# A change to a kernel

A Trainium2 kernel in raw Bass. Each change is traced through the code before it is run; then its result is given, and at the end why.

## The inputs

The reference program's inputs, by name, type and shape:

~~~text
x: float32 [6250, 128]
src: int32 [100000]
dst: int32 [100000]
edge_weight: float32 [100000]
L0_gnn_W_pre: float32 [128, 128]
L0_gnn_b_pre: float32 [128]
L0_gnn_W_conv: float32 [3, 128, 128]
L0_gnn_b_conv: float32 [3, 128]
L0_gnn_W_upd: float32 [3, 256, 128]
L0_gnn_b_upd: float32 [3, 128]
L1_gnn_W1: float32 [128, 128]
L1_gnn_b1: float32 [128]
L1_gnn_WA: float32 [128, 128]
L1_gnn_WB: float32 [4, 128]
L1_gnn_W2: float32 [128, 256]
L1_gnn_b2: float32 [128]
L2_gnn_W1: float32 [257, 128]
L2_gnn_b1: float32 [128]
L2_gnn_W2: float32 [128, 128]
L2_gnn_b2: float32 [128]
L2_gnn_U1: float32 [256, 128]
L2_gnn_c1: float32 [128]
L2_gnn_U2: float32 [128, 128]
L2_gnn_c2: float32 [128]
L3_gnn_W_msg: float32 [128, 128]
L3_gnn_b_msg: float32 [128]
L3_gnn_W_att: float32 [256, 1]
L3_gnn_b_att: float32 [1]
L3_gnn_W_ih: float32 [384, 128]
L3_gnn_b_ih: float32 [384]
L3_gnn_W_hh: float32 [384, 128]
L3_gnn_b_hh: float32 [384]
L3_gnn_gamma: float32 [128]
L3_gnn_beta: float32 [128]
~~~

## The kernel

This version passes the check below. Parts that the changes do not touch are left out, as marked.

~~~python
import concourse.bass as bass
from concourse import mybir
from contextlib import ExitStack
D = 128
N = 6250
E = 100000
P = 128
BLOCKS = -(-N // P)
NP_ = BLOCKS * P
TILES = -(-E // P)
GROUP = 4
RING = 16
SLOTS = -(-(TILES + BLOCKS - 1) // RING) * RING
SJ = -(-(SLOTS + GROUP) // P)
SPAD = SJ * P
# ... lines 16 to 23 stand in the diff
MIX = 4
BY_V = (0, 2)
LAG_O = 3
# ... lines 27 to 33 stand in the diff
CHUNK = 2048
CUTS = -(-E // CHUNK) - 1
STRIP = 8
KEYS = BLOCKS * STRIP
STRIPS = (NP_ + CUTS) // STRIP + 1
# ... lines 39 to 53 left out
L1, L2 = 0, 1
# ... lines 55 to 65 left out
ROWS = ["pre", "o1", "o2", "msg"]
# ... lines 67 to 85 left out
UNIT = {unit_: u for u, unit_ in enumerate(UNITS)}
def evacs(u):
    return EVAC[:u + 1].count(EVAC[u])
def gnn(nc, io, out):
    fp32, i32, bf16, fp16 = mybir.dt.float32, mybir.dt.int32, mybir.dt.bfloat16, mybir.dt.float16
    DVE = mybir.EngineType.DVE
    ALU, ACT = mybir.AluOpType, mybir.ActivationFunctionType
    ctx = ExitStack()
    with ctx:
        def sb(name, shape, dt=fp32):
            return ctx.enter_context(nc.sbuf_tensor(name, shape, dt))
        def sem(name):
            return ctx.enter_context(nc.semaphore(name))
# ... lines 99 to 102 left out
        tab1 = dram("tab_L1", [NP_, W_L1])
        tab2 = dram("tab_L2", [NP_, D])
# ... lines 105 to 107 left out
        rows_d = dram("rows_d", [2, SPAD, P], bf16)
        w_d = dram("w_d", [9, SPAD, P], bf16)
        c_d = dram("c_d", [3, D], bf16)
        pl = sb("planes", [P, 6, NP_])
        chunk = lambda p, c: pl[:, p, c * CH:(c + 1) * CH]
        block_of = lambda p, b: pl[:, p, b * P:(b + 1) * P]
        rg = sb("rg", [P, 2624])
        ring = rg[:, 0:RING * W_L1].rearrange("p (r w) -> p r w", w=W_L1)
        onehot = sb("onehot", [P, 2, GROUP, P])
# ... lines 117 to 122 stand in the diff
        real_row = sb("real_row", [P, ABUF, P], bf16)
        att = sb("att", [P, BLOCKS, SIDE])
        cbias = sb("cbias", [P, LAYERS])
        dlLT = sb("dlLT", [P, SPAD])
        blk = sb("blk", [1, SPAD], i32)
        cst = sb("cst", [P, 2 * P])
        slot_id = sb("slot_id", [P, SJ])
        matA = sb("matA", [P, len(MATS_A0), D])
# ... lines 131 to 139 left out
        stat = sb("stat", [P, 5, BLOCKS])
# ... lines 141 to 146 left out
        bsi = sb("bsi", [P, SJ], i32)
        ident, iota = cst[:, 0:P], cst[:, P:2 * P]
# ... lines 149 to 152 left out
        over_blocks = lambda name, k: brow[:, ROWS.index(name), :].rearrange("p (o d) -> p o d", o=1).broadcast_to([P, k, D])
        ps = ctx.enter_context(nc.psum_tensor("ps", [P, 8, 512], fp32))
        flat = ps[:, :, :].rearrange("p b n -> p (b n)")
        unit = lambda u, n=CH: flat[:, (u % 4) * 1024:(u % 4) * 1024 + n]
        ld_first, ld_cst, ld_x, ld_wA, ld_wB, ld_misc = (sem(f"ld_{n}") for n in ("first", "cst", "x", "wA", "wB", "misc"))
# ... lines 158 to 160 left out
        tab_written = sem("tab_written")
# ... lines 162 to 167 left out
        dve_setup = sem("dve_setup")
        node_done = sem("node_done")
        out_A, out_V = sem("out_A"), sem("out_V")
# ... lines 171 to 185 left out
        c_in = [sem(f"c_in{b}") for b in range(ABUF)]
        att_ready, prep_ready, adv_done = sem("att_ready"), sem("prep_ready"), sem("adv_done")
        gate_ready, weighted, pair_done = sem("gate_ready"), sem("weighted"), sem("pair_done")
        turn_in, turned = sem("turn_in"), sem("turned")
# ... lines 190 to 195 stand in the diff
        scaled_ready = sem("scaled_ready")
        scaled_by_v = sem("scaled_by_v")
        sig_ready = sem("sig_ready")
        rows_in = [sem(f"rows_in{q}") for q in range(QPL)]
# ... lines 200 to 217 left out
        out_sem = {"A": out_A, "V": out_V}
# ... lines 219 to 224 left out
        def await_unit(eng, name, c):
            eng.wait_ge(node_done, UNIT[name, c] + 1)
        rows_view = lambda p, w=D: pl[:, p, :].rearrange("p (b d) -> p b d", d=w)
        wide = lambda p, w: pl[:, p:p + 2, :].rearrange("p a n -> p (a n)")[:, 0:BLOCKS * w].rearrange("p (b d) -> p b d", d=w)
# ... lines 229 to 241 left out
        upper, ones = (pl[:, 4, 4 * SPAD + k * P:4 * SPAD + (k + 1) * P] for k in range(2))
        cw = scaled[0:1, 0, 0:2 * D].rearrange("p (c d) -> p c d", c=2)
        cpart = scaled[0:1, 1, 0:2 * D].bitcast(bf16).rearrange("p (c d) -> p c d", c=4)[:, 0:3, :]
        mean = scaled[:, 0, 0:BLOCKS * MIX].rearrange("p (b m) -> p b m", m=MIX)
        mrest = scaled[:, 1, 0:BLOCKS * MIX].rearrange("p (b m) -> p b m", m=MIX)
        mpart = scaled[:, 2, 0:BLOCKS * PARTS * MIX // 2].bitcast(bf16).rearrange("p (b k m) -> p b k m", k=PARTS, m=MIX)
# ... lines 248 to 254 stand in the diff
        hb_parts = [pl[:, 5, 0:half].bitcast(bf16), pl[:, 5, half:NP_].bitcast(bf16), pl[:, 3, 0:half].bitcast(bf16)]
        hb_rest = scaled[:, :, :].rearrange("p a n -> p (a n)")[:, 0:2 * CH].rearrange("p (t n) -> p t n", t=2)
        spare = pl[:, 1, 5 * SJ * P:]
        lead = BPAD + 1
# ... lines 259 to 312 left out
        selT = part(3, half, 0, 1).bitcast(bf16).rearrange("p (t n) -> p t n", t=2)
# ... lines 314 to 320 left out
        def used(p, s):
            return s + (CREDIT + p * SLOTS + 1)
        def added(p, s):
            return s + (CREDIT + p * (SLOTS + 1) + 2)
        def selected(p, q):
            return q + (p * (QUADS + 1) - (1 if p > L2 else 0) + 1)
        def steps_at(engine, at, n, top):
            return nc.values_load_multi_w_load_instructions(
                steps[0:1, bass.ds(at, n)], engines=[engine], min_val=0, max_val=top,
# ... lines 330 to 337 stand in the diff
            return q >= lag if isinstance(it, int) else True
        @block.sync
        def _(sp):
            sp.dma_start(fl[:, :, :], io["ends"]).then_inc(ld_first, 16)
            sp.dma_start(cst[:, :], io["cst"][:, 0:2 * P]).then_inc(ld_cst, 16)
            sp.dma_start(pl[:, 4, 4 * SPAD:4 * SPAD + 2 * P], io["cst"][:, 2 * P:4 * P]).then_inc(ld_cst, 16)
            sp.dma_start(slot_id[:, :], io["cst"][:, 4 * P:4 * P + SJ]).then_inc(ld_cst, 16)
            sp.dma_start(iota_s, io["cst"][:, 4 * P + SJ:4 * P + SJ + SPAD]).then_inc(ld_cst, 16)
            sp.dma_start(rows_view(5), io["x"].rearrange("(b p) d -> p b d", p=P)).then_inc(ld_x, 16)
            sp.dma_start(tiles_i[:, 0, :], io["es_ends"]).then_inc(ld_plan, 16)
            sp.dma_start(firsts_i[:, :], io["firsts"].rearrange("(o k) -> o k", o=1).broadcast_to([P, CUTS])).then_inc(ld_plan, 16)
            sp.dma_start(firsts[:, 0, :], io["first_no"].rearrange("(o k) -> o k", o=1).broadcast_to([P, CUTS])).then_inc(ld_plan, 16)
# ... lines 350 to 353 left out
            sp.dma_start(brow[:, :, :], io["brow"].rearrange("(o r) d -> o r d", o=1).broadcast_to([P, len(ROWS), D])).then_inc(ld_misc, 16)
# ... lines 355 to 358 left out
            sp.dma_start(blk_d[:].rearrange("(j q) -> q j", q=P), bsi[:, :], allow_slow_non_contiguous=True).then_inc(st_blk, 16)
            sp.wait_ge(st_blk, 16)
            sp.dma_start(blk[0:1, :], blk_d[:].rearrange("(o s) -> o s", o=1)).then_inc(ld_blk, 16)
            def table(stage, t, plane, w=D):
                both = pl[:, plane:plane + 2, :].rearrange("p a n -> p (a n)")
                for c in range(CHUNKS):
                    await_out(sp, stage, c)
                    sp.dma_start(dram_rows(t)[:, c * CB:(c + 1) * CB, :],
                                 both[:, c * CB * w:(c + 1) * CB * w].rearrange("p (b d) -> p b d", d=w)).then_inc(tab_written, 16)
            def load_rows(it, q):
                sp.wait_ge(run_ready, it * QPL + q + 1)
# ... lines 370 to 372 left out
                sp.dma_start(w9[0:9, q, :], w_d[:, bass.ds(s0, GROUP), :].rearrange("k g e -> k (g e)")).then_inc(rows_in[q], 16)
# ... lines 374 to 378 left out
            await_unit(sp, "t_keys", 4)
# ... lines 380 to 383 left out
            for s in range(BSLOTS):
# ... lines 385 to 388 left out
                sp.dma_start(A_d[:, bass.ds(rows[b], 1), :], strips[:, b:b + 1, :]).then_inc(strip_out[b], 16)
# ... lines 390 to 394 left out
            for n in range(LAYERS * VB):
# ... lines 396 to 401 left out
                sp.dma_start(real_row[:, n % ABUF, :], real_d[u:u + 1, :].broadcast_to([P, P])).then_inc(a_in[n % ABUF], 16)
                sp.dma_start(a_blk[n % ABUF][:, 0:VB_COLS[u]].rearrange("p (g r) k -> p g (r k)", r=STRIP), A_d[:, u * SPB:u * SPB + k, :]).then_inc(a_in[n % ABUF], 16)
            for c in range(CHUNKS):
                sp.wait_ge(elem, c + 1)
                sp.dma_start(dram_rows(x_keep)[:, c * CB:(c + 1) * CB, :], rows_view(2)[:, c * CB:(c + 1) * CB, :]).then_inc(x_moved, 16)
            table("t1", tab1, 3, W_L1)
            sp.wait_ge(x_moved, 16 * CHUNKS)
            for c in range(CHUNKS):
# ... lines 410 to 412 left out
                sp.dma_start(rows_view(1)[:, c * CB:(c + 1) * CB, :], dram_rows(x_keep)[:, c * CB:(c + 1) * CB, :]).then_inc(x_back, 16)
            sp.dma_start(matA[:, 0:len(MATS_A3), :], io["matsA3"]).then_inc(ld_wA, 16)
            table("t2", tab2, 4)
            sp.wait_ge(tab_written, 16 * CHUNKS * (L2 + 1))
# ... lines 417 to 420 left out
            await_unit(sp, "t3", CHUNKS - 1)
            sp.wait_ge(unlooped, LAYERS * VB)
            for q in range(PAIRS):
                for u in (2 * q, 2 * q + 1):
                    if q >= 2:
                        sp.wait_ge(prep_ready, q - 1)
                    sp.dma_start(real_row[:, u % ABUF, :], real_d[u:u + 1, :].broadcast_to([P, P])).then_inc(real_in[u % ABUF], 16)
# ... lines 428 to 432 left out
            for c in range(CHUNKS):
                await_out(sp, "o3", c)
                sp.dma_start(out.rearrange("(b p) d -> p b d", p=P)[:, c * CB:(c + 1) * CB, :], rows_view(1)[:, c * CB:(c + 1) * CB, :]).then_inc(done, 16)
            sp.wait_ge(done, 16 * CHUNKS)
        @block.gpsimd
        def _(pool):
            pool.wait_ge(dve_setup, 9)
            for j in range(SJ):
                pool.indirect_dma_start(got[:, j, :, :].rearrange("p c e -> p (c e)"), None, io["edges"].rearrange("t c e -> t (c e)"),
                                        bass.IndirectOffsetOnAxis(tsi[:, j:j + 1], 0)).then_inc(ld_slots, 16)
# ... lines 443 to 462 stand in the diff
                        pool.wait_ge(pooled, 3 * c + 2)
# ... lines 464 to 470 stand in the diff
        @block.vector
        def _(dve):
            chain = [0]
            def link(ins):
                chain[0] += 1
                ins.then_inc(dve_setup, 1)
                dve.wait_ge(dve_setup, chain[0])
            def statistics(n, xp, c):
# ... lines 479 to 488 left out
                dve.scalar_tensor_tensor(stat[:, 2, k], stat[:, 1, k], 0.25, stat[:, 2, k], ALU.mult, ALU.add).then_inc(sqrt_in, 1)
            def scales(n, c):
                k = slice(c * CB, (c + 1) * CB)
                dve.wait_ge(sqrt_out, CHUNKS * n + c + 1)
                link(dve.reciprocal(stat[:, 4, k], stat[:, 3, k]))
                dve.tensor_tensor(stat[:, 1, k], stat[:, 0, k], stat[:, 4, k], ALU.mult).then_inc(scales_ready, 1)
            def rows_out(stage, c, plane, bias=None):
                await_unit(dve, stage, c)
                src = unit(UNIT[stage, c]).rearrange("p (b d) -> p b d", d=D)
                dst = rows_view(plane)[:, c * CB:(c + 1) * CB, :]
                if bias is None:
# ... lines 500 to 516 stand in the diff
                dve.tensor_tensor(x, x, unit(UNIT[stage, c]).rearrange("p (b d) -> p b d", d=D), ALU.add).then_inc(out_V, 1)
            def add_and_count(n, stage, plane, c):
                add_chunk(stage, plane, c)
                dve.wait_ge(out_V, evacs(UNIT[stage, c]))
                statistics(n, plane, c)
            def bias_x(src, dst, bias, c):
                return dve.tensor_tensor(rows_view(dst)[:, c * CB:(c + 1) * CB, :], rows_view(src)[:, c * CB:(c + 1) * CB, :],
                                         over_blocks(bias, CB), ALU.add)
# ... lines 525 to 531 left out
            await_unit(dve, "off", 0)
            dve.tensor_copy(SM(2), unit(UNIT["off", 0], SJ)).then_inc(out_V, 1)
            dve.wait_ge(out_V, 1)
# ... lines 535 to 539 left out
            await_unit(dve, "slot", 0)
            dve.tensor_copy(small[:, 3:5, :].rearrange("p c j -> p j c"), unit(UNIT["slot", 0], 2 * SJ).rearrange("p (j c) -> p j c", c=2)).then_inc(out_V, 1)
            dve.wait_ge(out_V, 2)
            link(dve.tensor_scalar(SM(5), SM(3), 1.0, None, ALU.subtract))
            link(dve.tensor_copy(tsi[:, :], SM(5)))
            dve.wait_ge(ld_x, 16)
            for c in range(CHUNKS):
                statistics(0, 5, c)
            for c in range(CHUNKS):
                scales(0, c)
            dve.wait_ge(ld_slots, 32 * SJ)
            link(dve.tensor_copy(gotf, got))
# ... lines 552 to 558 stand in the diff
            link(dve.tensor_tensor(eq, dstf, dnextf, ALU.is_equal))
            link(dve.scalar_tensor_tensor(dlLr, eq, FAR, dlr, ALU.mult, ALU.add))
# ... lines 561 to 567 stand in the diff
            link(dve.tensor_copy(wpart[:, 0], got_w))
            link(dve.tensor_tensor(rest, got_w, wpart[:, 0], ALU.subtract))
            link(dve.tensor_copy(wpart[:, 1], rest))
            link(dve.tensor_tensor(rest, rest, wpart[:, 1], ALU.subtract))
            link(dve.tensor_copy(wpart[:, 2], rest))
            dve.wait_ge(ld_misc, 80)
            link(dve.tensor_copy(cpart[:, 0, :], cw[:, 0, :]))
            link(dve.tensor_tensor(cw[:, 1, :], cw[:, 0, :], cpart[:, 0, :], ALU.subtract))
            link(dve.tensor_copy(cpart[:, 1, :], cw[:, 1, :]))
            link(dve.tensor_tensor(cw[:, 1, :], cw[:, 1, :], cpart[:, 1, :], ALU.subtract))
            link(dve.tensor_copy(cpart[:, 2, :], cw[:, 1, :]))
            for s_, n_ in ((mm_done, CREDIT), (acc_done, CREDIT), (run_ready, QPL), (hid_out, QPL),
                           (msg_done, QPL), (msg_out, QPL), (runT_done, QPL), (runT_out, QPL), (maxed, QPL), (evacuated, BANKS)):
# ... lines 581 to 586 stand in the diff
                return dve.tensor_tensor(onehot[:, t % 2], a, b, ALU.is_equal)
            def add_group(p, it, s, bank, ready):
                first = blocks_at(DVE, it * RING + s)
# ... lines 590 to 596 stand in the diff
                planned_so_far[0] += 1
                ins.then_inc(planned, 1)
                dve.wait_ge(planned, planned_so_far[0])
            def over_edges(t):
                return t.rearrange("p (j o) -> p j o", o=1).broadcast_to([P, BJ, ES])
            await_unit(dve, "fold", 0)
            dve.tensor_copy(matA[:, 1:1 + LAYERS, :], unit(UNIT["fold", 0])[:, 0:LAYERS * D].rearrange("p (l d) -> p l d", d=D))
            dve.tensor_tensor(cbias[:, :], unit(UNIT["fold", 0])[:, LAYERS * D:LAYERS * D + LAYERS],
                              cols[:, COLS.index("u0"):COLS.index("u0") + LAYERS], ALU.add).then_inc(out_V, 1)
            dve.wait_ge(st_slots, 16 * 12)
            for c in range(CHUNKS + 1):
                if c < CHUNKS:
# ... lines 609 to 611 left out
                    dve.tensor_tensor(by_block(hb_rest[:, c % 2, :]), by_block(unit(UNIT["q0", c])), q_rows[0][:, c * CB:(c + 1) * CB, 0, :],
                                      ALU.subtract).then_inc(out_V, 1)
                if c >= 1:
                    cut = slice((c - 1) * CB, c * CB)
                    dve.wait_ge(q_mid, c)
                    dve.tensor_tensor(q_rows[0][:, cut, 2, :], by_block(hb_rest[:, (c - 1) % 2, :]), q_rows[0][:, cut, 1, :], ALU.subtract).then_inc(q_low, 1)
# ... lines 618 to 629 left out
            await_unit(dve, "when", 0)
            dve.tensor_copy(when[:, 0:2, :], unit(UNIT["when", 0], 2 * BJ).rearrange("p (n j) -> p n j", n=2)).then_inc(out_V, 1)
            dve.wait_ge(out_V, evacs(UNIT["when", 0]))
# ... lines 633 to 683 left out
            for s in range(BSLOTS):
                if s % HOTS == 0:
                    dve.wait_ge(counted, BANKS + max(s - HOTS, 0))
                    vals = src_val[:, :, s:s + HOTS].rearrange("p (o h) s -> p o h s", o=1).broadcast_to([P, P, 2, HOTS])
                    dve.tensor_tensor(src_hot[:, s // HOTS % 2].rearrange("p n (h s) -> p n h s", h=2), count_up.rearrange("p n (h s) -> p n h s", h=2),
                                      vals, ALU.is_equal).then_inc(src_ready, 1)
# ... lines 690 to 694 left out
            def unloop(n):
# ... lines 696 to 698 left out
                for j in range(2):
                    if 0 <= u - 1 + j < BLOCKS:
                        at = a_blk[b][:, 0:w, u - 1 + j]
# ... lines 702 to 705 left out
            def next_low(l, b):
                n = l * BLOCKS + b
                to = q_rows[(l + 1) % 2][:, b]
# ... lines 709 to 711 left out
                dve.tensor_tensor(next_left[:, b % 2, :], ps_next(b), to[:, 0, :], ALU.subtract).then_inc(next_rest, 1)
                dve.wait_ge(q_mid, CHUNKS + n + 1)
                dve.tensor_tensor(to[:, 2, :], next_left[:, b % 2, :], to[:, 1, :], ALU.subtract).then_inc(q_low, 1)
            for l in range(LAYERS):
                for u in range(VB + 2):
                    n, w = l * VB + u, VB_COLS[min(u, VB - 1)]
                    if u < VB:
# ... lines 719 to 734 left out
                        dve.tensor_tensor(agg_left[0:w, u % 2, :], agg_sum[0:w, u % 2, 0, :], agg_parts[0:w, u % 4, 0, :], ALU.subtract).then_inc(agg_rest, 1)
                        dve.wait_ge(agg_mid, n + 1)
                        dve.tensor_tensor(agg_parts[0:w, u % 4, 2, :], agg_left[0:w, u % 2, :], agg_parts[0:w, u % 4, 1, :], ALU.subtract).then_inc(agg_low, 1)
                    if l < LAYERS - 1 and u >= 3:
                        next_low(l, u - 3)
            for c in range(CHUNKS + 2):
# ... lines 741 to 743 left out
                    dve.wait_ge(ld_x2, 16)
                if c < CHUNKS:
                    add_and_count(1, "rows2", 5, c)
                if c >= 2:
# ... lines 748 to 796 stand in the diff
            link(dve.tensor_tensor(mrest, mrest, mpart[:, :, 1, :], ALU.subtract))
            dve.tensor_copy(mpart[:, :, 2, :], mrest).then_inc(means_ready, 1)
            for c in range(CHUNKS + LAG_O):
                if c < CHUNKS:
                    for m in range(MIX):
                        await_unit(dve, "mix", MIX * c + m)
                        dve.wait_ge(mixed, MIX * c + m + 1)
                        dve.tensor_tensor(chunk(m, c), chunk(m, c), unit(UNIT["mix", MIX * c + m]), ALU.mult).then_inc(out_V, 1)
                k = c - LAG_O
                if k >= 1:
                    dve.wait_ge(out_V, evacs(UNIT["o1", k - 1]))
# ... lines 808 to 811 left out
            dve.wait_ge(out_V, evacs(UNIT["o1", CHUNKS - 1]))
# ... lines 813 to 815 left out
            dve.memset(pl[:, 0, :], 0.0).then_inc(acc_done, 1)
            for c in range(CHUNKS):
                rows_out("t2", c, 4)
            for c in range(CHUNKS + 1):
                if c < CHUNKS:
# ... lines 821 to 824 left out
                    cut = slice(c * CH, (c + 1) * CH)
                    dve.tensor_tensor(hb_rest[:, c % 2, :], unit(u), hb_parts[0][:, cut], ALU.subtract).then_inc(out_V, 1)
                if c >= 1:
                    cut = slice((c - 1) * CH, c * CH)
                    dve.wait_ge(hb_mid, c)
                    dve.tensor_tensor(hb_parts[2][:, cut], hb_rest[:, (c - 1) % 2, :], hb_parts[1][:, cut], ALU.subtract).then_inc(hb_low, 1)
            def transposed_one_hots(it, q):
                dve.wait_ge(mm_done, used(L2, it * RING + q * GROUP - 2 * GROUP + GROUP - 1))
                dve.wait_ge(rows_in[q % QPL], (it + (q // QPL)) * 32 + 32)
                dve.tensor_scalar(selT[:, q % 2, :], rowbc[:, q % QPL, 0, :], slot_id[:, 0:1], None, ALU.is_equal).then_inc(st_ready, 1)
# ... lines 835 to 839 left out
            def max_step(it, q):
                at = LOOPS if isinstance(it, str) else it
# ... lines 842 to 850 left out
                if stages_of(it, q, 2):
                    one_hots(dlLT, q, at * RING + (q - 2) * GROUP).then_inc(sel_ready, 1)
                if stages_of(it, q, 3):
                    add_group(L2, at, (q - 3) * GROUP, 5 + (q - 3) % 2, lambda: dve.wait_ge(maxed, T + (QPL - 2)))
# ... lines 855 to 947 left out
        def _(act):
# ... lines 949 to 958 left out
            def normalise(n, c, xp, yp):
                act.wait_ge(scales_ready, CHUNKS * n + c + 1)
                for b in range(c * CB, (c + 1) * CB):
                    last = act.activation(rows_view(yp)[:, b, :], rows_view(xp)[:, b, :], ACT.Relu,
                                          scale=stat[:, 4, b:b + 1], bias=stat[:, 1, b:b + 1])
# ... lines 964 to 986 left out
            for c in range(CHUNKS + 1):
                if c < CHUNKS:
                    await_unit(act, "q0", c)
                    act.activation(q_rows[0][:, c * CB:(c + 1) * CB, 0, :], by_block(unit(UNIT["q0", c])), ACT.Copy).then_inc(q_top, 1)
                if c >= 1:
                    await_out(act, "q0", c - 1)
                    act.activation(q_rows[0][:, (c - 1) * CB:c * CB, 1, :], by_block(hb_rest[:, (c - 1) % 2, :]), ACT.Copy).then_inc(q_mid, 1)
            act.wait_ge(q_low, CHUNKS)
            act.wait_ge(ld_row, 16)
            for s in range(BSLOTS):
# ... lines 997 to 1001 left out
                act.activation(strips[:, b, :], flat[:, bass.ds(banks[b], KEYS)], ACT.Copy).then_inc(evacuated, 1)
            def next_top(l, b):
                n = l * BLOCKS + b
                to = q_rows[(l + 1) % 2][:, b]
                act.wait_ge(next_done, n + 1)
                act.activation(to[:, 0, :], ps_next(b), ACT.Copy).then_inc(q_top, 1)
                act.wait_ge(next_rest, n + 1)
                act.activation(to[:, 1, :], next_left[:, b % 2, :], ACT.Copy).then_inc(q_mid, 1)
            for l in range(LAYERS):
                for u in range(VB + 2):
                    n, w = l * VB + u, VB_COLS[min(u, VB - 1)]
                    if u < VB:
# ... lines 1014 to 1016 left out
                        act.activation(agg_parts[0:w, u % 4, 0, :], agg_sum[0:w, u % 2, 0, :], ACT.Copy).then_inc(agg_top, 1)
                        act.wait_ge(agg_rest, n + 1)
                        act.activation(agg_parts[0:w, u % 4, 1, :], agg_left[0:w, u % 2, :], ACT.Copy).then_inc(agg_mid, 1)
                    if 2 <= u < BLOCKS + 2:
                        act.wait_ge(new_done, l * BLOCKS + u - 1)
                        act.activation(block_of(2, u - 2), ps_new(u - 2), ACT.Relu, bias=cbias[:, l:l + 1]).then_inc(new_out, 1)
# ... lines 1023 to 1034 left out
                    out_chunk("H", c, chunk(5, c), ACT.Gelu, "g_b1")
                if c >= 1:
                    out_chunk("G", c - 1, chunk(1, c - 1), ACT.Gelu)
            act.wait_ge(elem, CHUNKS + 1)
            await_unit(act, "t1", CHUNKS - 1)
# ... lines 1040 to 1055 stand in the diff
                if c < CHUNKS:
                    for m in range(MIX):
                        act.activation(chunk(m, c), chunk(m, c), ACT.Gelu).then_inc(mixed, 1)
                    if c == 0:
                        for k in range(CHUNKS):
                            out_chunk("meanT", k, meanT[:, k * CH:(k + 1) * CH], ACT.Copy, rows=PARTS * MIX)
# ... lines 1062 to 1073 left out
            for c in range(CHUNKS + 1):
                if c < CHUNKS:
                    await_unit(act, "hb", c)
                    act.activation(hb_parts[0][:, c * CH:(c + 1) * CH], unit(UNIT["hb", c]), ACT.Copy).then_inc(hb_top, 1)
                if c >= 1:
                    await_out(act, "hb", c - 1)
                    act.activation(hb_parts[1][:, (c - 1) * CH:c * CH], hb_rest[:, (c - 1) % 2, :], ACT.Copy).then_inc(hb_mid, 1)
            def max_step(it, q):
                at = LOOPS if isinstance(it, str) else it
                T = at * QPL + q
                if not isinstance(it, str):
                    act.wait_ge(mm_done, used(L2, at * RING + q * GROUP + GROUP - 1))
                    act.wait_ge(msg_done, T + (QPL - 1))
                    act.activation(hidT[:, q % 2, :], ps[:, q % 2, :], ACT.Relu, bias=col("b1_")).then_inc(hid_out, 1)
                if stages_of(it, q, 1):
                    act.wait_ge(msg_done, T + QPL)
                    act.wait_ge(run_ready, T + (QPL - 1))
                    act.activation(msg, ps[:, 3, :], ACT.Identity, bias=col("b2")).then_inc(msg_out, 1)
                if stages_of(it, q, 2):
                    act.wait_ge(runT_done, T + (QPL - 1))
                    act.wait_ge(maxed, T + (QPL - 2))
                    act.activation(runT[:, :, :], ps[:, 4, :].rearrange("p (g n) -> p g n", g=GROUP), ACT.Copy).then_inc(runT_out, 1)
# ... lines 1096 to 1112 left out
            for q in range(PAIRS + 1):
                for k in range(TWOS if q < PAIRS else AT_AGG[1] + 1):
                    if q < PAIRS:
# ... lines 1116 to 1120 left out
                        for j in range(IN_TWO[k]):
                            last = act.activation(gate[:, t % 4, :, :, j], ps_adv(q).rearrange("p (i n) -> p i n", i=2), ACT.Sigmoid,
                                                  bias=att[:, 2 * k + j, 0:1])
# ... lines 1124 to 1137 left out
            for c in range(CHUNKS):
# ... lines 1139 to 1141 left out
                act.activation(chunk(3, c), chunk(3, c), ACT.Tanh, bias=col("in")).then_inc(gated, 1)
# ... lines 1143 to 1145 left out
            for c in range(CHUNKS):
                act.activation(chunk(3, c), chunk(4, c), ACT.Identity, scale=fin[:, 5:6], bias=fin[:, 7:8]).then_inc(gated, 1)
        @block.tensor
        def _(pe):
# ... lines 1150 to 1153 left out
            pe.matmul(unit(u, SJ), ones, SM(1), start=False, stop=True).then_inc(node_done, 1)
# ... lines 1155 to 1168 left out
            def transposed(stage, c, plane, ready):
                transposes(stage, c, plane, ready).then_inc(node_done, 1)
# ... lines 1171 to 1185 left out
            def product(stage, c, terms, ready):
                u = UNIT[stage, c]
                free_banks(pe, u)
                ready()
                for a, z in ((0, 512), (512, CH)):
                    for n, (mat, plane) in enumerate(terms):
                        last = pe.matmul(unit(u)[:, a:z], mat, chunk(plane, c)[:, a:z], start=(n == 0), stop=(n == len(terms) - 1))
                last.then_inc(node_done, 1)
# ... lines 1194 to 1208 stand in the diff
            for name, src, after in (("t_idx", srcf, 10), ("t_dl", dlr, 18), ("t_dlL", dlLr, 18)):
                pe.wait_ge(dve_setup, LN_STEPS + after)
                u = UNIT[name, 0]
                free_banks(pe, u)
                for j in range(SJ):
                    last = pe.transpose(unit(u, SPAD)[:, j * P:(j + 1) * P], src[:, j, :], ident)
# ... lines 1215 to 1240 left out
            pe.transpose(unit(u, P)[0:VB], vrel[:, :], ident).then_inc(node_done, 1)
# ... lines 1242 to 1251 left out
            pe.matmul(ps[:, BANKS - 1, 0:KEYS], no_weights, key_row, start=True, stop=True).then_inc(counted, BANKS)
# ... lines 1253 to 1305 left out
            for name, c in in_steps(L1_IN):
                if name == "H":
                    product(name, c, [(B("W1"), 4)], lambda: await_out(pe, "ln1", c))
                elif name == "G":
                    product(name, c, [(B("WA"), 5)], lambda: await_out(pe, "H", c))
                else:
                    transposes(name, c, 5, lambda: await_out(pe, "G", c))
# ... lines 1313 to 1330 stand in the diff
                u = UNIT["meanT", c]
                free_banks(pe, u)
                for b in range(CB):
                    last = pe.matmul(unit(u)[0:PARTS * MIX, b * P:(b + 1) * P], mpart[:, c * CB + b, :, :].rearrange("p k m -> p (k m)"),
# ... lines 1335 to 1357 left out
            pe.wait_ge(hb_low, CHUNKS)
            pe.wait_ge(ld_blk, 16)
            def max_step(it, q):
                at = LOOPS if isinstance(it, str) else it
# ... lines 1362 to 1368 stand in the diff
                        s = q * GROUP + g
                        to = ps[:, q % 2, g * P:(g + 1) * P]
# ... lines 1371 to 1377 stand in the diff
                    pe.wait_ge(hid_out, T + QPL)
                    pe.wait_ge(msg_out, T + (QPL - 1))
                    pe.matmul(ps[:, 3, :], B("W2"), hidT[:, (q - 1) % 2, :], start=True, stop=True).then_inc(msg_done, 1)
                if stages_of(it, q, 3):
                    pe.wait_ge(runT_out, T + (QPL - 2))
                    pe.wait_ge(sel_ready, selected(L2, T - 3))
                    pe.wait_ge(acc_done, added(L2, at * RING + (q - 5) * GROUP + GROUP - 1))
# ... lines 1385 to 1401 left out
            for name, c in in_steps(L2_OUT):
                if name == "u":
                    product(name, c, [(B("U1h"), 2), (B("U1a"), 0)], lambda: pe.wait_ge(acc_done, added(L2, SLOTS - 1)))
# ... lines 1405 to 1464 left out
def lay_out(inputs):
# ... lines 1466 to 1471 left out
    dst = np.concatenate([g["dst"], np.full(pad, NP_ - 1, i32)])
    src = np.concatenate([g["src"], np.zeros(pad, i32)])
    far = np.full(1, -1, i32)
# ... lines 1475 to 1525 left out
~~~

## The check

Each version is built for the chip and then run in the instruction-level simulator with its race detector on. The run must end, and the outputs must be finite and agree with the reference within bounds. A version can fail by a data race, a semaphore race, a deadlock, NaN or inf, wrong values, a read of memory that it has not written, or a refusal by the build. The simulator fills memory that was never written with NaN and refuses most reads of bytes that still belong to an earlier tile. The race detector takes semaphore waits and drains, with what follows from them, as order. Queue order serves between TensorE's matmuls and transposes, except in the row-tile case below; on another engine it does not order a compute instruction's write after an earlier compute instruction's read, whatever the distance. It also counts as data races, when nothing orders them, two engines on one PSUM bank and 32-partition quadrant, reads included; two matmuls from different row tiles of one tiling mode into one bank and quadrant; and two Pool instructions in which different Q7 cores both read or both write the same 16 partitions, the cores being counted from each operand's start partition. A wait on an engine's compute instruction covers its earlier compute instructions. Most reads of SBUF or PSUM bytes last written under another tensor's name are refused, padding included.

## Change 1, to the kernel above

~~~diff
--- before.py
+++ after.py
@@ -16,8 +16,12 @@
 TPAD = SJ * P
 QUADS = SLOTS // GROUP
 QPL = RING // GROUP
+MIX_RING = 2 * RING
+MIX_QPL = MIX_RING // GROUP
 CREDIT = RING + GROUP
 LOOPS = SLOTS // RING
+MIX_LOOPS = SLOTS // MIX_RING
+SUM_W = 16
 CB = 7
 CH = CB * P
 CHUNKS = BLOCKS // CB
@@ -27,7 +31,9 @@
 PARTS = 3
 LAYERS = 3
 LN_STEPS = 4 * CHUNKS
-W_L1 = D + 2 * MIX
+W_L1 = D + MIX + 8
+SIDES = 3 * MIX + 1
+SIDE_AT = 2 * (D + MIX)
 SIDE = 4
 ES = 256
 ES_TILES = -(-E // ES)
@@ -117,6 +123,7 @@
         scaled = sb("scaled", [P, 4, MIX * P])
         idxT = sb("idxT", [P, SPAD], i32)
         dlT = sb("dlT", [P, SPAD])
+        iota_b = sb("iota_b", [P, P], bf16)
         firsts = sb("firsts", [P, 2, CUTS])
         firsts_i = sb("firsts_i", [P, CUTS], i32)
         vrel = sb("vrel", [P, VB])
@@ -190,6 +197,7 @@
         split_step, split_done, folded, agg_out = sem("split_step"), sem("split_done"), sem("folded"), sem("agg_out")
         sqrt_in, sqrt_out = sem("sqrt_in"), sem("sqrt_out")
         gathered = [sem(f"gathered{q}") for q in range(QPL)]
+        mix_rows_in = [sem(f"mix_rows_in{q}") for q in range(MIX_QPL)]
         sel_ready = sem("sel_ready")
         mm_done = sem("mm_done")
         acc_done = sem("acc_done")
@@ -248,7 +256,13 @@
         ident_b = scaled[:, 3, 0:P // 2].bitcast(bf16)
         pick_b = scaled[0:PARTS * MIX, 3, P // 2:P // 2 + MIX * P // 2].bitcast(bf16).rearrange("p (m n) -> p m n", m=MIX)
         meanT = pl[0:PARTS * MIX, 4, 0:NP_ // 2].bitcast(bf16)
-        sums = pl[:, 4, :].rearrange("p (b n) -> p b n", n=P)
+        sums = pl[:, 4, 0:BLOCKS * SUM_W].rearrange("p (b n) -> p b n", n=SUM_W)
+        far = pl[:, 4, BLOCKS * SUM_W:BLOCKS * SUM_W + (MIX_RING - RING) * W_L1].rearrange("p (r w) -> p r w", w=W_L1)
+        mix_row = [ring[:, s, :] for s in range(RING)] + [far[:, s, :] for s in range(MIX_RING - RING)]
+        hot_b = onehot[:, :, :, :].rearrange("p a g n -> p (a g n)")[:, 0:GROUP * P].bitcast(bf16).rearrange("p (a g n) -> p a g n", a=2, g=GROUP)
+        dlT_b = dlT[:, 0:SPAD // 2].bitcast(bf16)
+        side_parts = pl[:, 3:5, :].rearrange("p a n -> p (a n)")[:, 0:BLOCKS * W_L1].bitcast(bf16).rearrange("p (b d) -> p b d", d=2 * W_L1)[:, :, SIDE_AT:]
+        side_rest = scaled[:, 1, 0:BLOCKS * MIX].rearrange("p (b m) -> p b m", m=MIX)
         SM = lambda i: small[:, i, :]
         srcf, dstf, dprevf, dnextf = (gotf[:, :, c, :] for c in range(4))
         half = NP_ // 2
@@ -330,8 +344,10 @@
                 skip_runtime_bounds_check_because="the set-up takes banks modulo their number, and rows from the strips and the dummies")[1]
         def blocks_at(engine, slot):
             return nc.values_load_multi_w_load_instructions(
-                blk[0:1, bass.ds(slot, GROUP)], engines=[engine], min_val=0, max_val=NP_ - P,
+                blk[0:1, bass.ds(slot, GROUP)], engines=[engine], min_val=0, max_val=BLOCKS - 1,
                 skip_runtime_bounds_check_because="the set-up clamps them")[1]
+        def block_at(plane, b):
+            return plane.rearrange("p (b n) -> p b n", n=P)[:, bass.ds(b, 1), :].rearrange("p o n -> p (o n)")
         def stages_of(it, q, lag):
             if isinstance(it, str):
                 return q < lag
@@ -443,20 +459,30 @@
             for j in range(SJ):
                 pool.indirect_dma_start(got_w[:, j, :], None, io["weights"],
                                         bass.IndirectOffsetOnAxis(tsi[:, j:j + 1], 0)).then_inc(ld_slots, 16)
-            def gather(p, table, width):
-                pool.wait_ge(tab_written, 16 * CHUNKS * (p + 1))
+            def gather_mix():
+                pool.wait_ge(tab_written, 16 * CHUNKS * (L1 + 1))
+                for t in range(QUADS):
+                    j = t % MIX_QPL
+                    if t >= MIX_QPL:
+                        pool.wait_ge(mm_done, used(L1, t * GROUP + GROUP - 1 - MIX_RING))
+                    for g in range(GROUP):
+                        at = t * GROUP + g
+                        pool.indirect_dma_start(mix_row[j * GROUP + g], None, tab1[:, :],
+                                                bass.IndirectOffsetOnAxis(idxT[:, at:at + 1], 0)).then_inc(mix_rows_in[j], 16)
+            def gather_max():
+                pool.wait_ge(tab_written, 16 * CHUNKS * (L2 + 1))
                 for t in range(QUADS):
                     q = t % QPL
-                    pool.wait_ge(mm_done, used(p, t * GROUP + GROUP - 1 - RING))
+                    pool.wait_ge(mm_done, used(L2, t * GROUP + GROUP - 1 - RING))
                     for g in range(GROUP):
                         at = t * GROUP + g
-                        pool.indirect_dma_start(ring[:, q * GROUP + g, 0:width], None, table[:, :],
+                        pool.indirect_dma_start(ring[:, q * GROUP + g, 0:D], None, tab2[:, :],
                                                 bass.IndirectOffsetOnAxis(idxT[:, at:at + 1], 0)).then_inc(gathered[q], 16)
             pool.wait_ge(planned, PLAN_TILES)
             for j in range(BJ):
                 pool.indirect_dma_start(got2[:, j, :, :].rearrange("p c e -> p (c e)"), None, io["pairs"],
                                         bass.IndirectOffsetOnAxis(when_i[:, 0, j:j + 1], 0)).then_inc(ld_pairs, 16)
-            gather(L1, tab1, W_L1)
+            gather_mix()
             for c in range(CHUNKS):
                 for n, (a, b, m) in enumerate(((0, 1, 1), (2, 3, 3), (0, 2, None))):
                     if m is None:
@@ -464,7 +490,7 @@
                     else:
                         await_out(pool, "mix", MIX * c + m)
                     pool.tensor_tensor(chunk(a, c), chunk(a, c), chunk(b, c), ALU.add).then_inc(pooled, 1)
-            gather(L2, tab2, D)
+            gather_max()
             for c in range(CHUNKS):
                 pool.wait_ge(gated, c + 1)
                 pool.tensor_tensor(chunk(4, c), chunk(2, c), chunk(3, c), ALU.subtract).then_inc(pooled, 1)
@@ -500,17 +526,17 @@
                     dve.tensor_copy(dst, src).then_inc(out_V, 1)
                 else:
                     dve.tensor_tensor(dst, src, over_blocks(bias, CB), ALU.add).then_inc(out_V, 1)
-            def wide_out(stage, c, plane, w, bias):
-                both = wide(plane, w)
-                await_unit(dve, stage, c)
-                src = unit(UNIT[stage, c], CH).rearrange("p (b d) -> p b d", d=D)
-                dst = both[:, c * CB:(c + 1) * CB, 0:D]
-                if bias is None:
-                    dve.tensor_copy(dst, src)
-                else:
-                    dve.tensor_tensor(dst, src, over_blocks(bias, CB), ALU.add)
-                dve.tensor_copy(both[:, c * CB:(c + 1) * CB, D:D + 4],
-                                unit(UNIT[stage, c], CH + 4 * CB)[:, CH:].rearrange("p (b d) -> p b d", d=4)).then_inc(out_V, 1)
+            def mix_table(c):
+                both = wide(3, W_L1)
+                k = slice(c * CB, (c + 1) * CB)
+                await_unit(dve, "t1", c)
+                dve.tensor_copy(both[:, k, 0:D], unit(UNIT["t1", c], CH).rearrange("p (b d) -> p b d", d=D))
+                mixers = unit(UNIT["t1", c], CH + MIX * CB)[:, CH:].rearrange("p (b m) -> p b m", m=MIX)
+                dve.tensor_copy(both[:, k, D:D + MIX], mixers)
+                link(dve.tensor_copy(side_parts[:, k, 0:MIX], mixers))
+                link(dve.tensor_tensor(side_rest[:, k, :], mixers, side_parts[:, k, 0:MIX], ALU.subtract))
+                link(dve.tensor_copy(side_parts[:, k, MIX:2 * MIX], side_rest[:, k, :]))
+                dve.tensor_tensor(side_parts[:, k, 2 * MIX:3 * MIX], side_rest[:, k, :], side_parts[:, k, MIX:2 * MIX], ALU.subtract).then_inc(out_V, 1)
             def add_chunk(stage, plane, c):
                 await_unit(dve, stage, c)
                 x = rows_view(plane)[:, c * CB:(c + 1) * CB, :]
@@ -552,7 +578,7 @@
             link(dve.tensor_scalar(bsi[:, :], got[:, :, 1, P - 1], 7, None, ALU.arith_shift_right))
             link(dve.tensor_tensor(SM(6), SM(4), bsi[:, :], ALU.subtract))
             link(dve.scalar_tensor_tensor(SM(7), slot_id[:, :], 1.0, SM(6), ALU.add, ALU.subtract))
-            link(dve.tensor_scalar(bsi[:, :], SM(7), float(BLOCKS - 1), float(P), ALU.min, ALU.mult))
+            link(dve.tensor_scalar(bsi[:, :], SM(7), float(BLOCKS - 1), None, ALU.min))
             link(dve.tensor_scalar(SM(8), SM(7), float(P), None, ALU.mult))
             first = small[:, 8:9, :].rearrange("p o j -> p j o").broadcast_to([P, SJ, P])
             link(dve.tensor_tensor(dlr, dstf, first, ALU.subtract))
@@ -561,7 +587,8 @@
             await_unit(dve, "t_idx", 0)
             dve.tensor_copy(idxT[:, :], unit(UNIT["t_idx", 0], SPAD)).then_inc(out_V, 1)
             await_unit(dve, "t_dl", 0)
-            dve.tensor_copy(dlT[:, :], unit(UNIT["t_dl", 0], SPAD)).then_inc(out_V, 1)
+            dve.tensor_copy(iota_b[:, :], iota)
+            dve.tensor_copy(dlT_b, unit(UNIT["t_dl", 0], SPAD)).then_inc(out_V, 1)
             link(dve.tensor_tensor(eq, dstf, dprevf, ALU.not_equal))
             link(dve.tensor_scalar(rr[:, :, 1, :], eq, LOW, None, ALU.mult))
             link(dve.tensor_copy(rr[:, :, 0, :], dlr))
@@ -581,6 +608,10 @@
                 dve.sem_inc(s_, n_)
             for s_ in strip_out:
                 dve.sem_inc(s_, 16)
+            def mix_hots(t, first_slot):
+                a = iota_b[:, :].rearrange("p (o n) -> p o n", o=1).broadcast_to([P, GROUP, P])
+                b = dlT_b[:, bass.ds(first_slot, GROUP)].rearrange("p (g o) -> p g o", o=1).broadcast_to([P, GROUP, P])
+                return dve.tensor_tensor(hot_b[:, t % 2], a, b, ALU.is_equal)
             def one_hots(dl, t, first_slot):
                 a = iota.rearrange("p (o n) -> p o n", o=1).broadcast_to([P, GROUP, P])
                 b = dl[:, bass.ds(first_slot, GROUP)].rearrange("p (g o) -> p g o", o=1).broadcast_to([P, GROUP, P])
@@ -590,7 +621,7 @@
                 ready()
                 for g in range(GROUP):
                     dve.wait_ge(acc_done, added(p, it * RING + (s + g - 1)))
-                    at = pl[:, 0, bass.ds(first[g], P)]
+                    at = block_at(pl[:, 0, :], first[g])
                     dve.tensor_tensor(at, at, ps[:, bank, g * P:(g + 1) * P], ALU.add).then_inc(acc_done, 1)
             planned_so_far = [0]
             def step(ins):
@@ -748,49 +779,51 @@
                     bias_x(5, 2, "o1", c - 2).then_inc(elem, 1)
             dve.memset(pl[:, 0, :], 0.0).then_inc(elem, 1)
             await_unit(dve, "t1", 0)
-            dve.memset(wide(3, W_L1)[:, :, D + MIX:W_L1], 1.0)
-            for c in range(CHUNKS):
-                wide_out("t1", c, 3, W_L1, None)
+            dve.memset(side_parts[:, :, 3 * MIX:], 1.0)
+            for c in range(CHUNKS):
+                mix_table(c)
             dve.wait_ge(x_moved, 16 * CHUNKS)
             dve.memset(pl[:, 2, :], 0.0)
             await_out(dve, "t1", CHUNKS - 1)
-            one_hots(dlT, 0, 0).then_inc(sel_ready, 1)
+            mix_hots(0, 0).then_inc(sel_ready, 1)
             dve.wait_ge(tab_written, 16 * CHUNKS * (L1 + 1))
-            dve.memset(pl[:, 4, :], 0.0).then_inc(acc_done, 1)
+            dve.memset(sums, 0.0).then_inc(acc_done, 1)
             dve.wait_ge(zeroed, 2)
-            def scale_last(it, q, g):
+            def scale_last(it, j, g):
                 if g == 0:
-                    dve.wait_ge(gathered[q % QPL], (it + q // QPL) * (16 * GROUP) + 16 * GROUP * (L1 * LOOPS + 1))
-                    dve.wait_ge(sel_ready, selected(L1, it * QPL + q))
-                s = (q % QPL) * GROUP + g
-                dve.tensor_scalar(scaled[:, g, (MIX - 1) * P:MIX * P], onehot[:, q % 2, g, :], ring[:, s, D + MIX - 1:D + MIX], None,
+                    dve.wait_ge(mix_rows_in[j % MIX_QPL], (it + j // MIX_QPL) * (16 * GROUP) + 16 * GROUP)
+                    dve.wait_ge(sel_ready, selected(L1, it * MIX_QPL + j))
+                s = (j % MIX_QPL) * GROUP + g
+                dve.tensor_scalar(scaled[:, g, (MIX - 1) * P:MIX * P], hot_b[:, j % 2, g, :], mix_row[s][:, D + MIX - 1:D + MIX], None,
                                   ALU.mult).then_inc(scaled_by_v, 1)
-            def mix_step(it, q, more=True):
-                one_hots(dlT, q + 1, it * RING + (q + 1) * GROUP).then_inc(sel_ready, 1)
-                first = blocks_at(DVE, it * RING + q * GROUP)
+            def mix_step(it, j, more=True):
+                mix_hots(j + 1, it * MIX_RING + (j + 1) * GROUP).then_inc(sel_ready, 1)
+                first = blocks_at(DVE, it * MIX_RING + j * GROUP)
                 for g in range(GROUP):
-                    s = q * GROUP + g
-                    dve.wait_ge(mm_done, used(L1, it * RING + s))
-                    dve.wait_ge(acc_done, added(L1, it * RING + s - 1))
-                    at = pl[:, 4, bass.ds(first[g], MIX + 1)]
-                    dve.tensor_tensor(at, at, ps[:, 2 * (s % 4) + 1, 0:MIX + 1], ALU.add)
-                    at = pl[:, 0:MIX, bass.ds(first[g], P)]
-                    dve.tensor_tensor(at, at, ps[:, 2 * (s % 4), :].rearrange("p (m n) -> p m n", n=P), ALU.add).then_inc(acc_done, 1)
+                    s = j * GROUP + g
+                    dve.wait_ge(mm_done, used(L1, it * MIX_RING + s))
+                    dve.wait_ge(acc_done, added(L1, it * MIX_RING + s - 1))
+                    at = sums[:, bass.ds(first[g], 1), 0:SIDES]
+                    dve.tensor_tensor(at, at, ps[:, 2 * g + 1, 0:SIDES].rearrange("p (o n) -> p o n", o=1), ALU.add)
+                    at = pl[:, 0:MIX, :].rearrange("p m (b n) -> p m b n", n=P)[:, :, bass.ds(first[g], 1), :]
+                    dve.tensor_tensor(at, at, ps[:, 2 * g, :].rearrange("p (m o n) -> p m o n", o=1, n=P), ALU.add).then_inc(acc_done, 1)
                     if more and g in BY_V:
-                        scale_last(it, q + 1, g)
+                        scale_last(it, j + 1, g)
             for g in BY_V:
                 scale_last(0, 0, g)
-            with dve.Fori(0, LOOPS - 1) as i:
-                for q in range(QPL):
-                    mix_step(i, q)
-            for q in range(QPL):
-                mix_step(LOOPS - 1, q, more=q < QPL - 1)
+            with dve.Fori(0, MIX_LOOPS - 1) as i:
+                for j in range(MIX_QPL):
+                    mix_step(i, j)
+            for j in range(MIX_QPL):
+                mix_step(MIX_LOOPS - 1, j, more=j < MIX_QPL - 1)
             dve.wait_ge(acc_done, added(L1, SLOTS - 1))
             dve.tensor_copy(ident_b, ident)
             dve.tensor_copy(pick_b, pick[:, :, :])
-            link(dve.tensor_scalar(stat[:, 3, :], sums[:, :, MIX], 1.0, None, ALU.max))
+            dve.tensor_tensor(mrest, sums[:, :, MIX:2 * MIX], sums[:, :, 2 * MIX:3 * MIX], ALU.add)
+            link(dve.tensor_scalar(stat[:, 3, :], sums[:, :, 3 * MIX], 1.0, None, ALU.max))
+            link(dve.tensor_tensor(mrest, mrest, sums[:, :, 0:MIX], ALU.add))
             link(dve.reciprocal(stat[:, 4], stat[:, 3]))
-            link(dve.tensor_tensor(mean, sums[:, :, 0:MIX], stat[:, 4, :].rearrange("p (b o) -> p b o", o=1).broadcast_to([P, BLOCKS, MIX]), ALU.mult))
+            link(dve.tensor_tensor(mean, mrest, stat[:, 4, :].rearrange("p (b o) -> p b o", o=1).broadcast_to([P, BLOCKS, MIX]), ALU.mult))
             link(dve.tensor_copy(mpart[:, :, 0, :], mean))
             link(dve.tensor_tensor(mrest, mean, mpart[:, :, 0, :], ALU.subtract))
             link(dve.tensor_copy(mpart[:, :, 1, :], mrest))
@@ -1040,16 +1073,16 @@
             act.activation(pl[:, 1, :], pl[:, 0, :], ACT.Copy).then_inc(zeroed, 1)
             act.wait_ge(tab_written, 16 * CHUNKS * (L1 + 1))
             act.activation(pl[:, 3, :], pl[:, 0, :], ACT.Copy).then_inc(zeroed, 1)
-            with act.Fori(0, LOOPS) as i:
-                for q in range(QPL):
-                    act.wait_ge(gathered[q], i * (16 * GROUP) + 16 * GROUP * (L1 * LOOPS + 1))
-                    act.wait_ge(sel_ready, selected(L1, i * QPL + q))
+            with act.Fori(0, MIX_LOOPS) as i:
+                for j in range(MIX_QPL):
+                    act.wait_ge(mix_rows_in[j], i * (16 * GROUP) + 16 * GROUP)
+                    act.wait_ge(sel_ready, selected(L1, i * MIX_QPL + j))
                     for g in range(GROUP):
-                        s = q * GROUP + g
-                        act.wait_ge(mm_done, used(L1, i * RING + s - 4))
+                        s = j * GROUP + g
+                        act.wait_ge(mm_done, used(L1, i * MIX_RING + s - 4))
                         for m in range(MIX - 1 if g in BY_V else MIX):
-                            last = act.activation(scaled[:, s % 4, m * P:(m + 1) * P], onehot[:, q % 2, g, :], ACT.Copy,
-                                                  scale=ring[:, s, D + m:D + m + 1])
+                            last = act.activation(scaled[:, g, m * P:(m + 1) * P], hot_b[:, j % 2, g, :], ACT.Copy,
+                                                  scale=mix_row[s][:, D + m:D + m + 1])
                         last.then_inc(scaled_ready, 1)
             act.wait_ge(acc_done, added(L1, SLOTS - 1))
             for c in range(CHUNKS + 2):
@@ -1194,15 +1227,6 @@
             def settled(*stages):
                 for stage in stages:
                     await_out(pe, stage, CHUNKS - 1)
-            def sum_edges(p):
-                with pe.Fori(0, LOOPS) as i:
-                    for q in range(QPL):
-                        pe.wait_ge(gathered[q], i * (16 * GROUP) + 16 * GROUP * (p * LOOPS + 1))
-                        pe.wait_ge(sel_ready, selected(p, i * QPL + q))
-                        pe.wait_ge(acc_done, added(p, i * RING + (q - 2) * GROUP + GROUP - 1))
-                        for g in range(GROUP):
-                            last = pe.matmul(ps[:, q % 2, g * P:(g + 1) * P], ring[:, q * GROUP + g, 0:D], onehot[:, q % 2, g, :], start=True, stop=True)
-                        last.then_inc(mm_done, GROUP)
             pe.wait_ge(ld_wA, 16)
             for c in range(CHUNKS):
                 transposed("ln0", c, 0, lambda: pe.wait_ge(normed, c + 1))
@@ -1313,18 +1337,19 @@
                     four_more(UNIT[name, c], c, 1, side[:, 0, :]).then_inc(node_done, 1)
             settled("t1")
             pe.wait_ge(acc_done, added(L1, -1))
-            with pe.Fori(0, LOOPS) as i:
-                for q in range(QPL):
-                    pe.wait_ge(gathered[q], i * (16 * GROUP) + 16 * GROUP * (L1 * LOOPS + 1))
-                    pe.wait_ge(sel_ready, selected(L1, i * QPL + q))
+            with pe.Fori(0, MIX_LOOPS) as i:
+                for j in range(MIX_QPL):
+                    pe.wait_ge(mix_rows_in[j], i * (16 * GROUP) + 16 * GROUP)
+                    pe.wait_ge(sel_ready, selected(L1, i * MIX_QPL + j))
                     for g in range(GROUP):
-                        s = q * GROUP + g
-                        pe.wait_ge(scaled_ready, i * RING + s + 1)
+                        s = j * GROUP + g
+                        pe.wait_ge(scaled_ready, i * MIX_RING + s + 1)
                         if g in BY_V:
-                            pe.wait_ge(scaled_by_v, i * (QPL * len(BY_V)) + q * len(BY_V) + BY_V.index(g) + 1)
-                        pe.wait_ge(acc_done, added(L1, i * RING + s - 4))
-                        pe.matmul(ps[:, 2 * (s % 4) + 1, 0:MIX + 1], onehot[:, q % 2, g, :], ring[:, s, D:D + MIX + 1], start=True, stop=True)
-                        pe.matmul(ps[:, 2 * (s % 4), :], ring[:, s, 0:D], scaled[:, s % 4, :], start=True, stop=True).then_inc(mm_done, 1)
+                            pe.wait_ge(scaled_by_v, i * (MIX_QPL * len(BY_V)) + j * len(BY_V) + BY_V.index(g) + 1)
+                        pe.wait_ge(acc_done, added(L1, i * MIX_RING + s - 4))
+                        sides = mix_row[s][:, D + MIX:W_L1].bitcast(bf16)[:, 0:SIDES]
+                        pe.matmul(ps[:, 2 * g + 1, 0:SIDES], hot_b[:, j % 2, g, :], sides, start=True, stop=True)
+                        pe.matmul(ps[:, 2 * g, :], mix_row[s][:, 0:D], scaled[:, g, :], start=True, stop=True).then_inc(mm_done, 1)
             pe.wait_ge(acc_done, added(L1, SLOTS - 1))
             pe.wait_ge(means_ready, 1)
             for c in range(CHUNKS):
@@ -1362,7 +1387,7 @@
                 T = at * QPL + q
                 if not isinstance(it, str):
                     first = blocks_at(mybir.EngineType.PE, at * RING + q * GROUP)
-                    pe.wait_ge(gathered[q], at * (16 * GROUP) + 16 * GROUP * (L2 * LOOPS + 1))
+                    pe.wait_ge(gathered[q], at * (16 * GROUP) + 16 * GROUP)
                     pe.wait_ge(st_ready, T + 1)
                     pe.wait_ge(hid_out, T + (QPL - 1))
                     for g in range(GROUP):
@@ -1371,7 +1396,7 @@
                         cut = slice(g * P, (g + 1) * P)
                         pe.matmul(to, ring[:, s, 0:D], ident, start=True, stop=False)
                         for k in range(PARTS):
-                            pe.matmul(to, hb_parts[k][:, bass.ds(first[g], P)], selT[:, q % 2, cut], start=False, stop=False)
+                            pe.matmul(to, block_at(hb_parts[k], first[g]), selT[:, q % 2, cut], start=False, stop=False)
                         last = pe.matmul(to, c9[:, :], w9[0:9, q, cut], start=False, stop=True)
                     last.then_inc(mm_done, GROUP)
                 if stages_of(it, q, 1):
~~~

### Trace

1. The hunks in order:
 - Constants: MIX_RING = 32, MIX_QPL = 8, MIX_LOOPS, SUM_W = 16. W_L1 goes from 136 to 140; SIDES = 13, SIDE_AT = 264.
 - New tensor `iota_b`, and eight semaphores `mix_rows_in`.
 - Views: `sums` shrinks, and `far`, `mix_row`, `hot_b`, `dlT_b`, `side_parts`, `side_rest` are new.
 - `blocks_at` yields block numbers, and `block_at` turns one into a slice.
 - Pool: `gather` splits into `gather_mix` and `gather_max`.
 - DVE: `mix_table` replaces `wide_out`; `bsi` loses its multiply; `dlT_b` and `iota_b` are filled; `mix_hots` is added; `add_group`, the mix loop and the means change.
 - ACT and PE: mix loops over 26 trips of 8 quads; `sum_edges` goes; L2 thresholds on `gathered` and the `hb_parts` index change.

2. Sizes. BLOCKS = 49 and NP_ = 6272. TILES = 782, so SLOTS = 832, SPAD = 896, QUADS = 208. 832/32 = 26 exactly, so MIX_LOOPS drops no slot. `ring` takes 16*140 = 2240 of 2624 columns of `rg`. Whether another view of `rg` starts below 2240 lies in left-out lines. `sums` is plane 4 columns 0 to 784, and `far` runs 784 + 16*140 = 3024, under 6272 and under `upper` at 3584. The table takes 49*140 = 6860 floats, which is plane 3 and plane 4 columns 0 to 588. `side_parts` is 280 bf16 per block from 264, so 16 wide. SBUF growth is 256 B.

3. Does `far` overwrite live bytes? Pool first waits for `tab_written` 112. SP signals that after `await_out(sp, "t1", c)` and after its own reads of columns 0 to 588. t1's last unit follows H's reads of plane 4 in PE order. The DVE `memset(sums, 0.0)` also waits on `tab_written` and covers only 0 to 784, disjoint from `far`. ACT zeroes plane 3, not 4. The suspicion closes.

4. Is the table fully written? `mix_table` writes 0:D, D:D+MIX and bf16 parts 0:4, 4:8, 8:12; the memset writes 12:16. The early memset reaches plane 4 up to column 588, inside chunk 0, whose H product precedes t1 unit 0. Each dependent pair is separated by `link`. The last subtract increments `out_V` once, as one evacuation, and covers the earlier copies. The PSUM reads end at 896 + 28 = 924 of 1024, with one PSUM input each.

5. Do the added links disturb fixed counts? The printed absolute waits, `dve_setup` 9, `LN_STEPS + 10` and `LN_STEPS + 18`, concern set-up links, whose number is unchanged: the `bsi` line keeps its link and the `iota_b` copy adds none. The 21 new links come later, and `link` waits on its running count.

6. `side_rest` lies in `scaled[:, 1, 0:196]`. `hb_rest` held those bytes earlier, and DVE waited for `q_mid` on all chunks, so ACT had read them. ACT's next write to `scaled` waits for `sel_ready` 1, which DVE issues after `mix_table` and after `await_out(dve, "t1", CHUNKS - 1)`. Ordered.

7. `gather_mix` omits the wait for t < 8. The old wait there needed only the credit DVE gave; `tab_written` comes later still in DVE's stream. For t = 8 it needs used(L1, 3) = 24 = 20 + 4, so quad 0's four matmuls. For t = 207 it needs used(L1, 799) = 820. PE waits for `scaled_ready` and `scaled_by_v` before those matmuls, so ACT's and DVE's reads of the slot are behind the same wait.

8. `mix_rows_in` rises 64 per use. PE and ACT wait for i*64 + 64; the last is 26*64 = 1664. DVE's `scale_last(it, 8, g)` waits on semaphore 0 for (it+1)*64 + 64, the next trip. A further round on a semaphore starts only after the matmuls of the earlier one, so partial increments from two rounds never mix; the Trainium skill asks for one semaphore per in-flight slot, and each quad position has its own.

9. One-hots. `hot_b` is 512 floats, hence 1024 bf16, two halves of 4*128. With eight quads a trip, parity holds over the back edge. `mix_hots(j+1)` overwrites the half of quad j-1; DVE has already waited in step j-1 for `mm_done` of that quad's last slot, which follows ACT's reads and DVE's own through `scaled_by_v`. The last call reads slots 832 to 835, within 896 written. `sel_ready` totals 209, as `selected` counts for L2. Bf16 holds integers to 256 exactly and larger ones stay above 127, so comparisons cannot turn true wrongly.

10. Is `iota_b` written before its read? The copy precedes the `t_dl` evacuation and many linked instructions, and its source `iota` shares one DMA with `ident`, which PE needed for t_dl. Closed.

11. PE and PSUM. The side product is bf16 by bf16, 13 columns in bank 2g+1; the main one is fp32, 512 columns in bank 2g. Reuse waits `added(L1, s-4)`; at s = 0 that is 18, under the 21 present. DVE waits used(s) = s + 21 before reading these banks. The Trainium skill counts two engines on one bank and quadrant as a collision; these waits keep them apart.

12. Block index. `bsi` is now at most 48 and `max_val` is 48. `sums[:, ds(48, 1), 0:13]`, the four-plane slice and `block_at` end inside their views. `hb_parts` are 6272 bf16 wide, 49*128. SM(8) still multiplies SM(7) by P itself. All three printed users moved to block numbers. Shapes [P,4,1,128] match on each operand.

13. Means. `mrest` shares `side_rest`'s bytes; the wait on `added(L1, SLOTS - 1)` puts the matmul reads of `scaled` behind. The unlinked add is covered by the next link's wait before `mrest` is read again. Column 12 is the count. `meanT` overwrites `sums` only after `means_ready`.

14. L2. `gathered` is now used only there, so 64 on trip 0 is right. `gather_max` at t = 3 waits used(L2, -1) = 852 = 20 + 832. `one_hots` in fp32 reuses `onehot` after all L1 matmuls.

15. No fault is found. The riskiest new access is the gather into `far`, closed by `pool.wait_ge(tab_written, 16 * CHUNKS * (L1 + 1))` at first and `mm_done` after. Left-out views of `rg` and `scaled` keep some doubt. The forecast is a pass.

Verdict before the run: it passes the check (chance of passing: 82 in 100).

### Result

The version passed the check. It also gave the right result on a Trainium2 chip.

## Why change 1 passed

A near version failed with a data race:

~~~text
RaceCondition: Single-core race (core 0)
WRITE(planes) without proper synchronization with prior op WRITE(planes) which is DVE instruction #4409, but this WRITE is only synchronized with DVE instructions through #4407.
Prior Instruction I-23751 : DVE Memset wait:S[node_done]>=54 out=[dt.bfloat16@planes_set+37896:[[75264, 128], [280, 49], [1, 16]]] mode=Const constant=16256 
Current Instruction I-23755 : DVE TensorCopy out=[dt.bfloat16@planes_set+37896:[[75264, 128], [280, 7], [1, 4]]] in=[dt.float32@ps_set+1920:[[4096, 128], [1, 28]]]  update:S[dve_setup]++1
Prior Instruction Traceback:
  File
~~~

From that version to this one:

~~~diff
--- before.py
+++ after.py
@@ -780,5 +780,5 @@
             dve.memset(pl[:, 0, :], 0.0).then_inc(elem, 1)
             await_unit(dve, "t1", 0)
-            dve.memset(side_parts, 1.0)
+            dve.memset(side_parts[:, :, 3 * MIX:], 1.0)
             for c in range(CHUNKS):
                 mix_table(c)
~~~

The easiest place to break was the bf16 side area, 16 values per block, which several DVE instructions fill without a wait after the first. `dve.memset(side_parts[:, :, 3 * MIX:], 1.0)` touches only values 12 to 15. `mix_table` writes values 0 to 3, 4 to 7 and 8 to 11, and its two unlinked copies fill fp32 columns 0 to 131, which end at bf16 264, where the side area starts. No byte is written twice, so no wait is needed after the memset; the copies, rest and subtract that depend on one another are separated by `link`.

The near version's `dve.memset(side_parts, 1.0)` covered all 16. Its message names the pair: I-23751, a Memset of `[280, 49], [1, 16]` at `planes_set+37896`, and I-23755, a TensorCopy of `[280, 7], [1, 4]` at the same offset. That copy is `link(dve.tensor_copy(side_parts[:, k, 0:MIX], mixers))` for the first chunk. DVE was synchronised only through #4407, while the memset is #4409.

The rule comes from the message and the check: two overlapping DVE writes need a wait or an explicit drain between them, queue order notwithstanding. The Trainium skill's DVE page measures a stale read after a write, not this write pair, so harm from it on a chip is not run.

The trace in hindsight. The forecast was right. Step 4 decided it: it lists memset 12:16 against parts 0:12, but never asks whether the memset overlaps the copies that follow it with no wait on it, the first linked `side_parts` copy among them, and step 15 names the `far` gather as riskiest instead.

Step 5, "The 21 new links", is false: `mix_table` adds 3*7 = 21 and `link(dve.tensor_tensor(mrest, mrest, sums[:, :, 0:MIX], ALU.add))` one more, 22.

Step 7, "The old wait there needed only the credit", is false for t = 4 to 7: the old wait at t = 4 asked used(L1, 3) = 24, above the credit of 20. With 32 slots the same form at t = 7 gives 20, so the omission is safe.

Step 2 and step 15 left other views of `rg` and `scaled` open; the pass settles them for this run. Step 3's unit order rests on left-out lines.

To carry over. When a fill and later packed writes on VectorE share one strided area, write out each instruction's element range, and where two ranges overlap look between them for a wait that covers the earlier write, or an explicit drain; here disjoint ranges made both unnecessary.
